# A change to a kernel

A Trainium2 kernel in raw Bass. Each change is traced through the code before it is run; then its result is given, and at the end why.

## The inputs

The reference program's inputs, by name, type and shape:

~~~text
L0_attn_X: float32 [8, 256, 128]
L0_attn_ln1_w: float32 [2, 128]
L0_attn_ln1_b: float32 [2, 128]
L0_attn_ln2_w: float32 [2, 128]
L0_attn_ln2_b: float32 [2, 128]
L0_attn_WQ: float32 [2, 8, 128, 16]
L0_attn_WK: float32 [2, 8, 128, 16]
L0_attn_WV: float32 [2, 8, 128, 16]
L0_attn_gn_w: float32 [2, 128]
L0_attn_gn_b: float32 [2, 128]
L0_attn_WG: float32 [2, 128, 128]
L0_attn_WO: float32 [2, 128, 128]
L0_attn_ffn_w1: float32 [2, 128, 512]
L0_attn_ffn_b1: float32 [2, 512]
L0_attn_ffn_w2: float32 [2, 512, 128]
L0_attn_ffn_b2: float32 [2, 128]
L0_ffn_w_gate: int32 [384, 128]
L0_ffn_w_up: int32 [384, 128]
L0_ffn_w_down: int32 [128, 384]
~~~

## The kernel

This version passes the check below. Parts that the changes do not touch are left out, as marked.

~~~python
from contextlib import ExitStack
import numpy as np
import concourse.bass as bass
from concourse import mybir
F32 = mybir.dt.float32
I32 = mybir.dt.int32
ALU = mybir.AluOpType
ACT = mybir.ActivationFunctionType
AX_X = mybir.AxisListType.X
P = 128
B, S, D = 8, 256, 128
L, H = 2, 8
HD = D // H
FFN = 512
HID = 384
T = S // P
G = 4
NF = FFN // P
NS = HID // P
EPS = 1e-5
QSCALE = float(np.float32(1.0 / 127.0))
LAST_LAG = 3
N_ITER = B + LAST_LAG
LOOP_START = LAST_LAG + 1
LN1W, LN1B, LN2W, LN2B, GNB, B1 = 0, L, 2 * L, 3 * L, 4 * L, 5 * L
NVEC = 5 * L + L * NF
def constants():
    half = HD // 2
    pos = np.arange(S, dtype=np.float64)
    scale = ((np.arange(0, HD, 2) + 0.4 * HD) / (1.4 * HD))[None, :] ** (pos / 64)[:, None]
    ang = pos[:, None] * (1.0 / 10000.0 ** (np.arange(half, dtype=np.float64) / half))[None, :]
    gamma = 1.0 - np.exp(np.linspace(np.log(1.0 / 32), np.log(1.0 / 64), H))
    sign = np.tile([-1.0, 1.0], half)
# ... lines 34 to 50 left out
IDENT, CAUSAL, SAMEHEAD, HEADMEAN, EVENODD = 0, P, 2 * P, 3 * P, 3 * P + H
NMASK = 3 * P + H + 2
def retention_kernel(nc, x, ln1_w, ln1_b, ln2_w, ln2_b, WQ, WK, WV, gn_w, gn_b, WG, WO,
# ... lines 54 to 56 left out
    with ctx:
        def sb(name, shape, dt=F32):
            return ctx.enter_context(nc.sbuf_tensor(name, shape, dt))
        def sem(name):
            return ctx.enter_context(nc.semaphore(name))
        def sem2(name):
            return [sem(f"{name}{s}") for s in range(L)]
# ... lines 64 to 90 left out
        nrm = [sb(f"nrm{s}", [P, T, D]) for s in range(L)]
        xT = [sb(f"xT{s}", [P, S]) for s in range(L)]
# ... lines 93 to 118 left out
        SC = ctx.enter_context(nc.psum_tensor("SC", [P, G, 512], F32))
        A = [ctx.enter_context(nc.psum_tensor(f"A{s}", [P, 512], F32)) for s in range(L)]
        F = [ctx.enter_context(nc.psum_tensor(f"F{k}", [P, 512], F32)) for k in range(2)]
# ... lines 122 to 130 left out
        x_turned, xT_ready, qkv_done, g_done, rot_parts, qk_ready, v_ready, g_ready = (
            sem2(n) for n in ("x_turned", "xT_ready", "qkv_done", "g_done", "rot_parts", "qk_ready", "v_ready", "g_ready"))
        qk_turned, qkT_ready, state_done, scores_done, state_ready, y_done, yT_ready, ysq_ready = (
            sem2(n) for n in ("qk_turned", "qkT_ready", "state_done", "scores_done", "state_ready", "y_done", "yT_ready", "ysq_ready"))
        gvar_done, gvar_ready, grstd_ready, grstd_turned, grstdT_ready, grstd_spread, ys_ready, z_ready, o_done, yres_ready = (
            sem2(n) for n in ("gvar_done", "gvar_ready", "grstd_ready", "grstd_turned", "grstdT_ready", "grstd_spread",
                              "ys_ready", "z_ready", "o_done", "yres_ready"))
        scores_first, scores_second = sem2("scores_first"), sem2("scores_second")
        yb_ready, y_turned, y2T_ready, ffn2_done, x1_ready = (
            sem2(n) for n in ("yb_ready", "y_turned", "y2T_ready", "ffn2_done", "ffn_out"))
        ffn1_done = [[sem(f"ffn1_done{s}_{k}") for k in range(2)] for s in range(L)]
        h_ready = [[sem(f"h_ready{s}_{k}") for k in range(2)] for s in range(L)]
        xn_kept, s_turned, snT_ready, down_done, side_ready, ybx_ready, stored = (
            sem(n) for n in ("xn_kept", "s_turned", "snT_ready", "down_done", "side_ready", "ybx_ready", "stored"))
        gu_done = [sem(f"gu_done{k}") for k in range(NS)]
        sg_ready = [sem(f"sg_ready{k}") for k in range(NS)]
        sh_ready = [sem(f"sh_ready{k}") for k in range(NS)]
        def on(j):
            return not isinstance(j, int) or 0 <= j < B
        def wait(eng, s, value):
            if isinstance(value, int):
                if value > 0:
                    eng.wait_ge(s, value)
            else:
                eng.wait_ge(s, value)
        def passed(eng, s, j):
            wait(eng, s, j + 1)
        def bank_free(eng, *users):
            for s, j in users:
                if on(j):
                    passed(eng, s, j)
                    return
        def run(eng, iteration):
            for i in range(LOOP_START):
                iteration(i)
            with eng.Fori(LOOP_START, B - 1) as i:
                iteration(i)
            for i in range(B - 1, N_ITER):
                iteration(i)
        col = lambda k: vcol[:, k:k + 1]
        ident = msk[:, IDENT:IDENT + P]
        vp_flat = [vpad[s][:, :, :, :, :].rearrange("p t g a k -> p t g (a k)") for s in range(L)]
        def v_heads(s, t):
            v = vpad[s][:, t, :, :, :]
            return v[:, :, 0::3, :]
        SIDE_BANK = [1, 0, 0]
        FFN_BANK = [[1, 0], [0, 1]]
        MASK_ORDER = [[(2, 3), (0, 1)], [(0, 1), (2, 3)]]
        def tiles_of(buf, j):
            return buf[:, bass.ds(j * T, T), :]
        def tile_of(buf, j):
            return lambda t: buf[:, bass.ds(j * T + t, 1), :].rearrange("p a d -> p (a d)")
        block = ctx.enter_context(nc.Block())
        @block.sync
        def _(sp):
# ... lines 186 to 194 left out
            for k, W in enumerate((w_gate, w_up)):
                sp.dma_start(qint[k][:, :, :], W.rearrange("(n p) d -> p n d", p=P)).then_inc(ld_q, 16)
            sp.dma_start(qint[2][:, :, :], w_down.rearrange("p (n q) -> p n q", n=NS)).then_inc(ld_q, 16)
            for s in range(L):
                sp.dma_start(gw[s][:, :], gn_w[s:s + 1, :].partition_broadcast(T * H)).then_inc(ld_gw[s], 16)
            for k, W in enumerate((WQ, WK, WV)):
                sp.dma_start(wqkv[1][:, k, :, :], W[1].rearrange("h d k -> d h k")).then_inc(ld_qkv[1], 16)
            o_v = out.rearrange("b (t p) d -> p (b t) d", p=P)
            def iteration(i):
                j = i - 3
                if on(j):
                    passed(sp, x1_ready[1], j)
                    sp.dma_start(o_v[:, bass.ds(j * T, T), :], osb[:, :, :]).then_inc(stored, 16)
            run(sp, iteration)
            sp.wait_ge(stored, 16 * B)
        @block.scalar
        def _(act):
            act.dma_start(wg[0][:, :], WG[0]).then_inc(ld_wg[0], 16)
            act.dma_start(wo[0][:, :], WO[0]).then_inc(ld_wo[0], 16)
            act.dma_start(xall[:, T:, :], x.rearrange("b (t p) d -> p (b t) d", p=P)[:, T:, :]).then_inc(ld_x, 16)
            act.dma_start(spr[:, :, :], spread.rearrange("p (t d) -> p t d", t=T)).then_inc(ld_spr, 16)
            for s in range(L):
                act.dma_start(w1[s][:, :], ffn_w1[s]).then_inc(ld_w1[s], 16)
                act.dma_start(w2[s][:, :, :], ffn_w2[s].rearrange("(n p) d -> p n d", p=P)).then_inc(ld_w2[s], 16)
                act.dma_start(b2[s][:, :], ffn_b2[s:s + 1, :].partition_broadcast(P)).then_inc(ld_b2[s], 16)
            act.dma_start(wg[1][:, :], WG[1]).then_inc(ld_wg[1], 16)
            act.dma_start(wo[1][:, :], WO[1]).then_inc(ld_wo[1], 16)
            def x_affine(s, j):
                passed(act, x_turned[s], j)
                wait(act, g_done[s], j)
                nc.scalar.activation(xT[s][:, :], A[s][:, 0:S], ACT.Identity, bias=col(LN1B + s),
                                     scale=col(LN1W + s)).then_inc(xT_ready[s], 1)
            def keep_xn(j):
                passed(act, ln_done[0], j)
                nc.scalar.activation(tiles_of(lin[0], j), xn[:, :, :], ACT.Copy).then_inc(xn_kept, 1)
            def gate(s, j):
                passed(act, g_done[s], j)
                wait(act, z_ready[s], j)
                nc.scalar.activation(gT[s][:, :], A[s][:, 0:S], ACT.Silu).then_inc(g_ready[s], 1)
            def values(s, j):
                passed(act, rot_parts[s], j)
                wait(act, y_done[s], j)
                for t in range(T):
                    v = nc.scalar.activation(v_heads(s, t), SC[:, 2 * s + t, 2 * D:3 * D].rearrange(
                        "p (g a k) -> p g a k", g=G, a=2), ACT.Copy)
                v.then_inc(v_ready[s], 1)
            def qk_evacuate(s, j):
                passed(act, qk_turned[s], j)
                wait(act, y_done[s], j)
                nc.scalar.activation(qT[s][:, :], A[s][:, 0:S], ACT.Copy)
                for r in range(2):
                    k = nc.scalar.activation(kT[s][:, r, :], A[s][:, S:2 * S], ACT.Identity,
                                             scale=msk[:, EVENODD + r:EVENODD + r + 1])
                k.then_inc(qkT_ready[s], 1)
            def y_evacuate(s, j):
                passed(act, y_done[s], j)
                wait(act, ys_ready[s], j)
                nc.scalar.activation(yT[s][:, :], A[s][:, 0:S], ACT.Copy).then_inc(yT_ready[s], 1)
                wait(act, gvar_done[s], j)
                nc.scalar.activation(ysq[s][:, :], A[s][:, 0:S], ACT.Square).then_inc(ysq_ready[s], 1)
            def y_affine(s, j):
                passed(act, y_turned[s], j)
                wait(act, ffn1_done[s][1], j)
                nc.scalar.activation(y2T[s][:, :], F[s][:, 0:S], ACT.Identity, bias=col(LN2B + s),
                                     scale=col(LN2W + s)).then_inc(y2T_ready[s], 1)
            def ffn_silu(s, k, j):
                wait(act, ffn2_done[s], j)
                passed(act, ffn1_done[s][k], j)
                for r in range(2):
                    n = 2 * k + r
                    h = nc.scalar.activation(hT[s][:, n, :], F[FFN_BANK[s][k]][:, r * S:(r + 1) * S], ACT.Silu,
                                             bias=col(B1 + s * NF + n))
                h.then_inc(h_ready[s][k], 1)
            def side_input(j):
                passed(act, s_turned, j)
                wait(act, gu_done[NS - 1], j)
                nc.scalar.activation(snT[:, :], F[1][:, 0:S], ACT.Copy).then_inc(snT_ready, 1)
            def side_silu(k, j):
                passed(act, gu_done[k], j)
                wait(act, sh_ready[k], j)
                nc.scalar.activation(sg[:, k, :], F[SIDE_BANK[k]][:, 0:S], ACT.Silu).then_inc(sg_ready[k], 1)
            def iteration(i):
                j0, j1, j2, j3 = i, i - 1, i - 2, i - 3
                if on(j0):
                    x_affine(0, j0)
                    side_input(j0)
                    gate(0, j0)
                    keep_xn(j0)
                if on(j1):
                    y_affine(0, j1)
                if on(j0):
                    values(0, j0)
                if on(j3):
                    y_evacuate(1, j3)
                if on(j1):
                    ffn_silu(0, 0, j1)
                    ffn_silu(0, 1, j1)
                if on(j0):
                    side_silu(0, j0)
                    qk_evacuate(0, j0)
                    side_silu(1, j0)
                    side_silu(2, j0)
                if on(j2):
                    x_affine(1, j2)
                    gate(1, j2)
                if on(j3):
                    y_affine(1, j3)
                if on(j2):
                    values(1, j2)
                if on(j0):
                    y_evacuate(0, j0)
                if on(j3):
                    ffn_silu(1, 0, j3)
                    ffn_silu(1, 1, j3)
                if on(j2):
                    qk_evacuate(1, j2)
            act.wait_ge(vec_ready, 1)
            act.wait_ge(pad_ready, 1)
            run(act, iteration)
        @block.gpsimd
        def _(pool):
            nc.gpsimd.memset(half[:, :], -0.5)
            nc.gpsimd.memset(eps[:, :], EPS).then_inc(half_ready, 1)
            for s in range(L):
                last = nc.gpsimd.memset(vpad[s][:, :, :, :, :], 0.0)
            last.then_inc(pad_ready, 1)
            pool.wait_ge(half_ready, 1)
            def ln_root(k, j):
                passed(pool, ln_mv[k], j)
                nc.gpsimd.tensor_tensor(ve[k][:, :], mv[k][:, :, 1], eps[:, :], ALU.add).then_inc(ln_eps[k], 1)
                passed(pool, ln_eps[k], j)
                wait(pool, ln_done[k], j)
                nc.gpsimd.tensor_tensor(rs[k][:, :], ve[k][:, :], half[:, 0:T], ALU.pow).then_inc(ln_rstd[k], 1)
            def rotate_sum(s, j):
                passed(pool, rot_parts[s], j)
                wait(pool, state_done[s], j)
                nc.gpsimd.tensor_tensor(qk[s][:, :, :], rcos[s][:, :, :], rsin[s][:, :, :], ALU.add).then_inc(qk_ready[s], 1)
            def group_root(s, j):
                passed(pool, gvar_ready[s], j)
                wait(pool, grstd_turned[s], j)
                nc.gpsimd.tensor_tensor(grs[s][:, :], gve[s][:, :], half[:, :], ALU.pow).then_inc(grstd_ready[s], 1)
            def residual_plus_bias(s, j):
                passed(pool, yres_ready[s], j)
                wait(pool, x1_ready[s], j)
                nc.gpsimd.tensor_tensor(yb[s][:, :, :], yres[s][:, :, :],
                                        b2[s][:, :].unsqueeze(1).broadcast_to([P, T, D]), ALU.add).then_inc(yb_ready[s], 1)
                if s == L - 1:
                    passed(pool, yb_ready[s], j)
                    passed(pool, side_ready, j)
                    nc.gpsimd.tensor_tensor(ybx[:, :, :], yb[s][:, :, :], tiles_of(xall, j),
                                            ALU.add).then_inc(ybx_ready, 1)
            def iteration(i):
                j0, j1, j2, j3 = i, i - 1, i - 2, i - 3
                if on(j0):
                    rotate_sum(0, j0)
                if on(j1):
                    residual_plus_bias(0, j1)
                if on(j3):
                    group_root(1, j3)
                if on(j1):
                    ln_root(2, j1)
                if on(j3):
                    ln_root(4, j3)
                if on(j2):
                    rotate_sum(1, j2)
                if on(i + 1):
                    ln_root(0, i + 1)
                if on(j0):
                    group_root(0, j0)
                if on(i + 1):
                    ln_root(1, i + 1)
                if on(j3):
                    residual_plus_bias(1, j3)
                if on(j0):
                    ln_root(3, j0)
            pool.wait_ge(ld_b2[0], 16)
            pool.wait_ge(ld_b2[1], 16)
            ln_root(0, 0)
            ln_root(1, 0)
            run(pool, iteration)
        @block.vector
        def _(dve):
            def ln_statistics(k, src, j):
                wait(dve, ln_eps[k], j)
                if not isinstance(j, int):
                    passed(dve, ld_x, j)
                for t in range(T):
                    b = nc.vector.bn_stats(st[k][:, t, :], src(t))
                b.then_inc(ln_stats[k], 1)
                dve.wait_ge(ld_x, 32)
                passed(dve, ln_stats[k], j)
                for t in range(T):
                    b = nc.vector.bn_aggr(mv[k][:, t, :], st[k][:, t, :])
                b.then_inc(ln_mv[k], 1)
            def ln_normalise(k, dst, src, j):
                passed(dve, ln_rstd[k], j)
                for t in range(T):
                    b = nc.vector.tensor_scalar(dst[:, t, :], src(t), mv[k][:, t, 0:1], rs[k][:, t:t + 1],
                                                ALU.subtract, ALU.mult)
                b.then_inc(ln_done[k], 1)
            def tile(buf):
                return lambda t: buf[:, t, :]
            def input_stats(j):
                ln_statistics(0, tile_of(xall, j), j)
            def input_norm(j):
                if not (isinstance(j, int) and j == 0):
                    passed(dve, s_turned, j - 1)
                    passed(dve, xn_kept, j - 1)
                ln_normalise(0, xn, tile_of(xall, j), j)
            def ln1_stats(s, j):
                if s == 1:
                    dve.wait_ge(ld_x, 32)
                passed(dve, [ln_done[0], x1_ready[0]][s], j)
                ln_statistics(1 + s, tile(xn) if s == 0 else tile_of(lin[s], j), j)
            def ln1_norm(s, j):
                wait(dve, x_turned[s], j)
                ln_normalise(1 + s, nrm[s], tile(xn) if s == 0 else tile_of(lin[s], j), j)
            def rotate(s, j):
                passed(dve, qkv_done[s], j)
                wait(dve, qk_ready[s], j)
                q = SC[:, 2 * s:2 * s + 2, 0:2 * D]
                nc.vector.tensor_tensor(rcos[s][:, :, :], q, rot[:, 0, :, :], ALU.mult)
                for t in range(T):
                    pairs = SC[:, 2 * s + t, 0:2 * D].rearrange("p (n a) -> p n a", a=2)[:, :, ::-1]
                    r = nc.vector.tensor_tensor(rsin[s][:, t, :].rearrange("p (n a) -> p n a", a=2), pairs,
                                                rot[:, 1, t, :].rearrange("p (n a) -> p n a", a=2), ALU.mult)
                r.then_inc(rot_parts[s], 1)
            def mask_state(s, j):
                passed(dve, state_done[s], j)
                wait(dve, y_done[s], j)
                nc.vector.tensor_tensor(stm[s][:, :], A[s][:, 0:D], msk[:, SAMEHEAD:SAMEHEAD + P],
                                        ALU.mult).then_inc(state_ready[s], 1)
            def mask_scores(s, k, j):
                if k == 0:
                    passed(dve, scores_done[s], j)
                    wait(dve, y_done[s], j)
                causal = msk[:, CAUSAL:CAUSAL + P].unsqueeze(1).broadcast_to([P, 2 * T, P])
                for g in MASK_ORDER[s][k]:
                    m = nc.vector.tensor_tensor(sc[s][:, g, :, :], SC[:, g, :].rearrange("p (a n) -> p a n", n=P),
                                                causal, ALU.mult)
                m.then_inc([scores_first, scores_second][k][s], 1)
            def group_variance(s, j):
                passed(dve, gvar_done[s], j)
                wait(dve, grstd_ready[s], j)
                nc.vector.tensor_scalar(gve[s][:, :], A[s][:, 0:T * H], EPS, None, ALU.add).then_inc(gvar_ready[s], 1)
            def group_rstd(s, j):
                passed(dve, grstd_turned[s], j)
                wait(dve, grstd_spread[s], j)
                nc.vector.tensor_copy(grT[s][:, :], A[s][0:T * H, 0:P]).then_inc(grstdT_ready[s], 1)
            def gate_y(s, j):
                passed(dve, grstd_spread[s], j)
                passed(dve, yT_ready[s], j)
                nc.vector.tensor_tensor(ys[s][:, :], A[s][:, 0:S], yT[s][:, :], ALU.mult).then_inc(ys_ready[s], 1)
                passed(dve, ys_ready[s], j)
                passed(dve, g_ready[s], j)
                wait(dve, o_done[s], j)
                nc.vector.scalar_tensor_tensor(out=zT[s][:, :], in0=ys[s][:, :], scalar=col(GNB + s), in1=gT[s][:, :],
                                               op0=ALU.add, op1=ALU.mult).then_inc(z_ready[s], 1)
            def add_residual(s, j):
                passed(dve, o_done[s], j)
                if s == 0:
                    passed(dve, xn_kept, j)
                wait(dve, yb_ready[s], j)
                nc.vector.tensor_tensor(yres[s][:, :, :], A[s][:, 0:S].rearrange("p (t d) -> p t d", t=T),
                                        tiles_of(lin[s], j), ALU.add).then_inc(yres_ready[s], 1)
            def ln2_stats(s, j):
                passed(dve, yres_ready[s], j)
                ln_statistics(3 + s, tile(yres[s]), j)
            def ln2_norm(s, j):
                wait(dve, y_turned[s], j)
                ln_normalise(3 + s, nrm2[s], tile(yres[s]), j)
            def layer0_out(j):
                passed(dve, ffn2_done[0], j)
                passed(dve, yb_ready[0], j)
                nc.vector.tensor_tensor(tiles_of(lin[1], j), F[1][:, 0:S].rearrange("p (t d) -> p t d", t=T),
                                        yb[0][:, :, :], ALU.add).then_inc(x1_ready[0], 1)
            def layer1_out(j):
                passed(dve, ffn2_done[1], j)
                passed(dve, ybx_ready, j)
                if on(j - 1):
                    wait(dve, stored, 16 * j)
                nc.vector.tensor_tensor(osb[:, :, :], F[1][:, 0:S].rearrange("p (t d) -> p t d", t=T),
                                        ybx[:, :, :], ALU.add).then_inc(x1_ready[1], 1)
            def side_product(k, j):
                passed(dve, sg_ready[k], j)
                wait(dve, down_done, j)
                nc.vector.tensor_tensor(sh[:, k, :], F[SIDE_BANK[k]][:, S:2 * S], sg[:, k, :], ALU.mult).then_inc(sh_ready[k], 1)
            def side_out(j):
                passed(dve, down_done, j)
                nc.vector.tensor_tensor(tiles_of(xall, j), F[0][:, 0:S].rearrange("p (t d) -> p t d", t=T),
                                        tiles_of(xall, j), ALU.add).then_inc(side_ready, 1)
            def side_weights():
                dve.wait_ge(ld_q, 48)
                for k in range(3):
                    q = nc.vector.tensor_scalar(qflt[k][:, :, :], qint[k][:, :, :], QSCALE, None, ALU.mult)
                q.then_inc(qflt_ready, 1)
            def side_weights_out():
                dve.wait_ge(sw_turned, 1)
                for k in range(2):
                    nc.vector.tensor_copy(sw[k][:, :, :], SC[:, 2 + k, 0:NS * P].rearrange("p (n q) -> p n q", n=NS))
                nc.vector.tensor_copy(sw[2][:, :, :], F[0][:, 0:NS * P].rearrange("p (n q) -> p n q", n=NS)).then_inc(sw_ready, 1)
            def centre_values(s):
                dve.wait_ge(ld_qkv[s], 48)
                nc.vector.tensor_reduce(vmean[s][:, :], wqkv[s][:, 2, :, :], AX_X, ALU.add).then_inc(wv_sum[s], 1)
                dve.wait_ge(wv_sum[s], 1)
                nc.vector.tensor_scalar(vmean[s][:, :], vmean[s][:, :], -1.0 / HD, None, ALU.mult).then_inc(wv_mean[s], 1)
                dve.wait_ge(wv_mean[s], 1)
                nc.vector.tensor_tensor(wqkv[s][:, 2, :, :], wqkv[s][:, 2, :, :],
                                        vmean[s][:, :].unsqueeze(2).broadcast_to([P, H, HD]), ALU.add).then_inc(wv_ready[s], 1)
            def spread_weights(s):
                dve.wait_ge(ld_gw[s], 16)
                nc.vector.tensor_tensor(gspread[s][:, :, :], spr[:, :, :],
                                        gw[s][:, :].unsqueeze(1).broadcast_to([T * H, T, D]), ALU.mult).then_inc(gspread_ready[s], 1)
            def iteration(i):
                j0, j1, j2, j3 = i, i - 1, i - 2, i - 3
                if on(j1):
                    ln2_norm(0, j1)
                if on(j0):
                    rotate(0, j0)
                if isinstance(i, int) and i == 0:
                    side_weights_out()
                if on(i + 1):
                    input_stats(i + 1)
                if on(j3):
                    group_variance(1, j3)
                if on(j0):
                    side_product(0, j0)
                    side_product(1, j0)
                    mask_state(0, j0)
                if on(j3):
                    group_rstd(1, j3)
                if on(j1):
                    layer0_out(j1)
                    ln1_stats(1, j1)
                if on(j3):
                    gate_y(1, j3)
                if on(j0):
                    side_product(2, j0)
                    mask_scores(0, 0, j0)
                if on(j3):
                    add_residual(1, j3)
                    ln2_stats(1, j3)
                if on(j0):
                    mask_scores(0, 1, j0)
                if on(j1):
                    ln1_norm(1, j1)
                if on(j3):
                    ln2_norm(1, j3)
                if on(j2):
                    rotate(1, j2)
                if on(i + 1):
                    input_norm(i + 1)
                    ln1_stats(0, i + 1)
                if on(j0):
                    group_variance(0, j0)
                    side_out(j0)
                if on(j2):
                    mask_state(1, j2)
                if on(i + 1):
                    ln1_norm(0, i + 1)
                if on(j0):
                    group_rstd(0, j0)
                if on(j3):
                    layer1_out(j3)
                if on(j0):
                    gate_y(0, j0)
                if on(j2):
                    mask_scores(1, 0, j2)
                if on(j0):
                    add_residual(0, j0)
                    ln2_stats(0, j0)
                if on(j2):
                    mask_scores(1, 1, j2)
            dve.wait_ge(ld_x, 32)
            input_stats(0)
            dve.wait_ge(vec_turned, 1)
            nc.vector.tensor_copy(vcol[:, :], A[0][:, 0:NVEC]).then_inc(vec_ready, 1)
            input_norm(0)
            ln1_stats(0, 0)
            ln1_norm(0, 0)
            centre_values(0)
            dve.wait_ge(ld_spr, 16)
            spread_weights(0)
            side_weights()
            spread_weights(1)
            centre_values(1)
            dve.wait_ge(ld_rot, 16)
            run(dve, iteration)
        @block.tensor
        def _(pe):
            mm = nc.tensor.matmul
            def x_turn(s, j):
                passed(pe, ln_done[1 + s], j)
                bank_free(pe, (yres_ready[s], j - 1))
                for t in range(T):
                    m = nc.tensor.transpose(A[s][:, t * P:(t + 1) * P], nrm[s][:, t, :], ident)
                m.then_inc(x_turned[s], 1)
            def project(s, j):
                passed(pe, xT_ready[s], j)
                for t in range(T):
                    m = mm(SC[:, 2 * s + t, 0:3 * D], xT[s][:, t * P:(t + 1) * P],
                           wqkv[s][:, :, :, :].rearrange("p c h k -> p (c h k)"), start=True, stop=True)
                m.then_inc(qkv_done[s], 1)
                mm(A[s][:, 0:S], wg[s][:, :], xT[s][:, :], start=True, stop=True).then_inc(g_done[s], 1)
            def qk_turn(s, j):
                passed(pe, qk_ready[s], j)
                passed(pe, g_ready[s], j)
                for c in range(2):
                    for t in range(T):
                        m = nc.tensor.transpose(A[s][:, (c * T + t) * P:(c * T + t + 1) * P],
                                                qk[s][:, t, c * D:(c + 1) * D], ident)
                m.then_inc(qk_turned[s], 1)
            def state(s, j):
                passed(pe, qkT_ready[s], j)
                passed(pe, v_ready[s], j)
                mm(A[s][:, 0:D], qk[s][:, 0, D:2 * D], v_heads(s, 0), start=True, stop=True).then_inc(state_done[s], 1)
            def scores(s, r, t, j):
                for g in range(G):
                    rows = slice(32 * g, 32 * g + 32)
                    m = mm(SC[:, g, (r * T + t) * P:(r * T + t + 1) * P], kT[s][rows, r, t * P:(t + 1) * P],
                           qT[s][rows, t * P:(t + 1) * P], start=True, stop=True)
                if (r, t) == (1, T - 1):
                    m.then_inc(scores_done[s], 1)
            def attend(s, j):
                passed(pe, scores_first[s], j)
                passed(pe, scores_second[s], j)
                passed(pe, state_ready[s], j)
                for r in range(2):
                    for t in range(T):
                        for g in range(G):
                            head = vp_flat[s][:, t, g, 32 * r:32 * r + 32]
                            mm(A[s][32 * g:32 * g + 32, t * P:(t + 1) * P], head, sc[s][:, g, r * T + t, :],
                               start=(r == 0 and t == 0), stop=(r == 1 and t == 0), skip_group_check=True)
                mm(A[s][:, P:2 * P], stm[s][:, :], qT[s][:, P:2 * P], start=False, stop=True,
                   skip_group_check=True).then_inc(y_done[s], 1)
            def variance(s, j):
                passed(pe, ysq_ready[s], j)
                for t in range(T):
                    m = mm(A[s][:, t * H:(t + 1) * H], ysq[s][:, t * P:(t + 1) * P], msk[:, HEADMEAN:HEADMEAN + H],
                           start=True, stop=True)
                m.then_inc(gvar_done[s], 1)
            def rstd_turn(s, j):
                passed(pe, grstd_ready[s], j)
                nc.tensor.transpose(A[s][0:T * H, 0:P], grs[s][:, :], ident).then_inc(grstd_turned[s], 1)
            def rstd_spread(s, j):
                passed(pe, grstdT_ready[s], j)
                for t in range(T):
                    m = mm(A[s][:, t * P:(t + 1) * P], gspread[s][:, t, :], grT[s][:, :], start=True, stop=True)
                m.then_inc(grstd_spread[s], 1)
            def project_out(s, j):
                passed(pe, z_ready[s], j)
                for t in range(T):
                    m = mm(A[s][:, t * P:(t + 1) * P], zT[s][:, t * P:(t + 1) * P], wo[s][:, :], start=True, stop=True)
                m.then_inc(o_done[s], 1)
            def y_turn(s, j):
                passed(pe, ln_done[3 + s], j)
                for t in range(T):
                    m = nc.tensor.transpose(F[s][:, t * P:(t + 1) * P], nrm2[s][:, t, :], ident)
                m.then_inc(y_turned[s], 1)
            def ffn_in(s, k, j):
                for r in range(2):
                    n = 2 * k + r
                    m = mm(F[FFN_BANK[s][k]][:, r * S:(r + 1) * S], w1[s][:, n * P:(n + 1) * P], y2T[s][:, :], start=True, stop=True)
                m.then_inc(ffn1_done[s][k], 1)
            def ffn_out(s, t, j):
                passed(pe, h_ready[s][0], j)
                passed(pe, h_ready[s][1], j)
                for n in range(NF):
                    m = mm(F[1][:, t * P:(t + 1) * P], hT[s][:, n, t * P:(t + 1) * P], w2[s][:, n, :],
                           start=(n == 0), stop=(n == NF - 1))
                if t == T - 1:
                    m.then_inc(ffn2_done[s], 1)
            def side_turn(j):
                passed(pe, ln_done[0], j)
                for t in range(T):
                    m = nc.tensor.transpose(F[1][:, t * P:(t + 1) * P], xn[:, t, :], ident)
                m.then_inc(s_turned, 1)
            def side_in(k, j):
                passed(pe, snT_ready, j)
                b = F[SIDE_BANK[k]]
                mm(b[:, 0:S], sw[0][:, k, :], snT[:, :], start=True, stop=True)
                mm(b[:, S:2 * S], sw[1][:, k, :], snT[:, :], start=True, stop=True).then_inc(gu_done[k], 1)
            def side_down(j):
                for k in range(NS):
                    passed(pe, sh_ready[k], j)
                for t in range(T):
                    for k in range(NS):
                        m = mm(F[0][:, t * P:(t + 1) * P], sh[:, k, t * P:(t + 1) * P], sw[2][:, k, :],
                               start=(k == 0), stop=(k == NS - 1))
                m.then_inc(down_done, 1)
            def side_weights():
                pe.wait_ge(qflt_ready, 1)
                for k in range(3):
                    b = [SC[:, 2, :], SC[:, 3, :], F[0][:, :]][k]
                    for n in range(NS):
                        m = nc.tensor.transpose(b[:, n * P:(n + 1) * P], qflt[k][:, n, :], ident)
                m.then_inc(sw_turned, 1)
                pe.wait_ge(sw_ready, 1)
            def iteration(i):
                j0, j1, j2, j3 = i, i - 1, i - 2, i - 3
                if on(j0):
                    x_turn(0, j0)
                    bank_free(pe, (x1_ready[1], j3 - 1), (x1_ready[0], j1 - 1), (sh_ready[0], j0 - 1))
                    side_turn(j0)
                    bank_free(pe, (scores_first[1], j3), (scores_second[0], j0 - 1))
                    project(0, j0)
                if isinstance(i, int) and i == 0:
                    side_weights()
                if on(j1):
                    bank_free(pe, (side_ready, j0 - 1))
                    y_turn(0, j1)
                if on(j3):
                    attend(1, j3)
                if on(j1):
                    passed(pe, y2T_ready[0], j1)
                    bank_free(pe, (snT_ready, j0), (x1_ready[1], j3 - 1))
                    ffn_in(0, 0, j1)
                    ffn_in(0, 1, j1)
                if on(j3):
                    variance(1, j3)
                if on(j0):
                    bank_free(pe, (h_ready[0][0], j1), (snT_ready, j0))
                    side_in(0, j0)
                    qk_turn(0, j0)
                    bank_free(pe, (h_ready[0][1], j1), (side_ready, j0 - 1))
                    side_in(1, j0)
                    state(0, j0)
                    bank_free(pe, (scores_second[1], j3), (scores_second[0], j0 - 1))
                    scores(0, 0, 0, j0)
                if on(j1):
                    bank_free(pe, (sh_ready[0], j0), (h_ready[0][0], j1))
                    ffn_out(0, 0, j1)
                if on(j0):
                    scores(0, 0, 1, j0)
                if on(j1):
                    ffn_out(0, 1, j1)
                if on(j3):
                    rstd_turn(1, j3)
                if on(j0):
                    scores(0, 1, 0, j0)
                if on(j3):
                    rstd_spread(1, j3)
                if on(j0):
                    bank_free(pe, (sh_ready[1], j0))
                    side_in(2, j0)
                    scores(0, 1, 1, j0)
                if on(j3):
                    project_out(1, j3)
                if on(j2):
                    x_turn(1, j2)
                    bank_free(pe, (scores_first[0], j0), (scores_second[1], j3))
                    project(1, j2)
                if on(j3):
                    bank_free(pe, (x1_ready[0], j1), (x1_ready[1], j3 - 1))
                    y_turn(1, j3)
                if on(j0):
                    attend(0, j0)
                if on(j3):
                    passed(pe, y2T_ready[1], j3)
                    bank_free(pe, (sh_ready[2], j0), (h_ready[0][1], j1), (h_ready[1][0], j3 - 1))
                    ffn_in(1, 0, j3)
                    ffn_in(1, 1, j3)
                if on(j0):
                    variance(0, j0)
                if on(j2):
                    qk_turn(1, j2)
                if on(j0):
                    bank_free(pe, (h_ready[1][0], j3), (sh_ready[2], j0))
                    side_down(j0)
                if on(j2):
                    state(1, j2)
                    bank_free(pe, (scores_second[0], j0), (scores_second[1], j3))
                    scores(1, 0, 0, j2)
                if on(j3):
                    ffn_out(1, 0, j3)
                if on(j2):
                    scores(1, 0, 1, j2)
                if on(j3):
                    ffn_out(1, 1, j3)
                if on(j0):
                    rstd_turn(0, j0)
                if on(j2):
                    scores(1, 1, 0, j2)
                if on(j0):
                    rstd_spread(0, j0)
                if on(j2):
                    scores(1, 1, 1, j2)
                if on(j0):
                    project_out(0, j0)
            pe.wait_ge(ld_msk, 16)
            pe.wait_ge(ld_vec, 16 * 6)
            nc.tensor.transpose(A[0][:, 0:NVEC], vrow[:, :], msk[0:NVEC, IDENT:IDENT + NVEC]).then_inc(vec_turned, 1)
            pe.wait_ge(vec_ready, 1)
            for s in range(L):
                pe.wait_ge(ld_wg[s], 16)
                pe.wait_ge(ld_wo[s], 16)
                pe.wait_ge(ld_w1[s], 16)
                pe.wait_ge(ld_w2[s], 16)
# ... lines 793 to 795 left out
_INS = ["L0_attn_X", "L0_attn_ln1_w", "L0_attn_ln1_b", "L0_attn_ln2_w", "L0_attn_ln2_b", "L0_attn_WQ", "L0_attn_WK",
        "L0_attn_WV", "L0_attn_gn_w", "L0_attn_gn_b", "L0_attn_WG", "L0_attn_WO", "L0_attn_ffn_w1", "L0_attn_ffn_b1",
        "L0_attn_ffn_w2", "L0_attn_ffn_b2", "L0_ffn_w_gate", "L0_ffn_w_up", "L0_ffn_w_down"]
def kernel(**inputs):
# ... lines 800 to 804 left out
    for name, a in given:
        arrays[f"in_{name}"] = a
        args.append(nc.dram_tensor(f"in_{name}", a.shape, mybir.dt.from_np(a.dtype), kind="ExternalInput").ap())
    out = nc.dram_tensor("out", (B, S, D), F32, kind="ExternalOutput").ap()
# ... lines 809 to 812 left out
~~~

## The check

Each version is built for the chip and then run in the instruction-level simulator with its race detector on. The run must end, and the outputs must be finite and agree with the reference within bounds. A version can fail by a data race, a semaphore race, a deadlock, NaN or inf, wrong values, a read of memory that it has not written, or a refusal by the build. The simulator fills memory that was never written with NaN and refuses most reads of bytes that still belong to an earlier tile.

## Change 1, to the kernel above

~~~diff
--- before.py
+++ after.py
@@ -19,7 +19,7 @@
 NS = HID // P
 EPS = 1e-5
 QSCALE = float(np.float32(1.0 / 127.0))
-LAST_LAG = 3
+LAST_LAG = 2
 N_ITER = B + LAST_LAG
 LOOP_START = LAST_LAG + 1
 LN1W, LN1B, LN2W, LN2B, GNB, B1 = 0, L, 2 * L, 3 * L, 4 * L, 5 * L
@@ -201,7 +201,7 @@
                 sp.dma_start(wqkv[1][:, k, :, :], W[1].rearrange("h d k -> d h k")).then_inc(ld_qkv[1], 16)
             o_v = out.rearrange("b (t p) d -> p (b t) d", p=P)
             def iteration(i):
-                j = i - 3
+                j = i - 2
                 if on(j):
                     passed(sp, x1_ready[1], j)
                     sp.dma_start(o_v[:, bass.ds(j * T, T), :], osb[:, :, :]).then_inc(stored, 16)
@@ -222,7 +222,7 @@
             def x_affine(s, j):
                 passed(act, x_turned[s], j)
                 wait(act, g_done[s], j)
-                nc.scalar.activation(xT[s][:, :], A[s][:, 0:S], ACT.Identity, bias=col(LN1B + s),
+                nc.scalar.activation(xT[s][:, :], F[s][:, 0:S], ACT.Identity, bias=col(LN1B + s),
                                      scale=col(LN1W + s)).then_inc(xT_ready[s], 1)
             def keep_xn(j):
                 passed(act, ln_done[0], j)
@@ -274,18 +274,18 @@
                 wait(act, sh_ready[k], j)
                 nc.scalar.activation(sg[:, k, :], F[SIDE_BANK[k]][:, 0:S], ACT.Silu).then_inc(sg_ready[k], 1)
             def iteration(i):
-                j0, j1, j2, j3 = i, i - 1, i - 2, i - 3
+                j0, j1, j2 = i, i - 1, i - 2
                 if on(j0):
                     x_affine(0, j0)
                     side_input(j0)
                     gate(0, j0)
                     keep_xn(j0)
+                if on(j2):
+                    y_evacuate(1, j2)
                 if on(j1):
                     y_affine(0, j1)
                 if on(j0):
                     values(0, j0)
-                if on(j3):
-                    y_evacuate(1, j3)
                 if on(j1):
                     ffn_silu(0, 0, j1)
                     ffn_silu(0, 1, j1)
@@ -294,20 +294,20 @@
                     qk_evacuate(0, j0)
                     side_silu(1, j0)
                     side_silu(2, j0)
-                if on(j2):
-                    x_affine(1, j2)
-                    gate(1, j2)
-                if on(j3):
-                    y_affine(1, j3)
-                if on(j2):
-                    values(1, j2)
+                if on(j1):
+                    x_affine(1, j1)
+                    gate(1, j1)
                 if on(j0):
                     y_evacuate(0, j0)
-                if on(j3):
-                    ffn_silu(1, 0, j3)
-                    ffn_silu(1, 1, j3)
-                if on(j2):
-                    qk_evacuate(1, j2)
+                if on(j2):
+                    y_affine(1, j2)
+                if on(j1):
+                    values(1, j1)
+                if on(j2):
+                    ffn_silu(1, 0, j2)
+                    ffn_silu(1, 1, j2)
+                if on(j1):
+                    qk_evacuate(1, j1)
             act.wait_ge(vec_ready, 1)
             act.wait_ge(pad_ready, 1)
             run(act, iteration)
@@ -344,27 +344,27 @@
                     nc.gpsimd.tensor_tensor(ybx[:, :, :], yb[s][:, :, :], tiles_of(xall, j),
                                             ALU.add).then_inc(ybx_ready, 1)
             def iteration(i):
-                j0, j1, j2, j3 = i, i - 1, i - 2, i - 3
+                j0, j1, j2 = i, i - 1, i - 2
                 if on(j0):
                     rotate_sum(0, j0)
                 if on(j1):
                     residual_plus_bias(0, j1)
-                if on(j3):
-                    group_root(1, j3)
+                if on(j2):
+                    group_root(1, j2)
                 if on(j1):
                     ln_root(2, j1)
-                if on(j3):
-                    ln_root(4, j3)
-                if on(j2):
-                    rotate_sum(1, j2)
+                if on(j2):
+                    ln_root(4, j2)
+                if on(j1):
+                    rotate_sum(1, j1)
                 if on(i + 1):
                     ln_root(0, i + 1)
                 if on(j0):
                     group_root(0, j0)
                 if on(i + 1):
                     ln_root(1, i + 1)
-                if on(j3):
-                    residual_plus_bias(1, j3)
+                if on(j2):
+                    residual_plus_bias(1, j2)
                 if on(j0):
                     ln_root(3, j0)
             pool.wait_ge(ld_b2[0], 16)
@@ -506,7 +506,7 @@
                 nc.vector.tensor_tensor(gspread[s][:, :, :], spr[:, :, :],
                                         gw[s][:, :].unsqueeze(1).broadcast_to([T * H, T, D]), ALU.mult).then_inc(gspread_ready[s], 1)
             def iteration(i):
-                j0, j1, j2, j3 = i, i - 1, i - 2, i - 3
+                j0, j1, j2 = i, i - 1, i - 2
                 if on(j1):
                     ln2_norm(0, j1)
                 if on(j0):
@@ -515,56 +515,56 @@
                     side_weights_out()
                 if on(i + 1):
                     input_stats(i + 1)
-                if on(j3):
-                    group_variance(1, j3)
+                if on(j2):
+                    group_variance(1, j2)
                 if on(j0):
                     side_product(0, j0)
                     side_product(1, j0)
                     mask_state(0, j0)
-                if on(j3):
-                    group_rstd(1, j3)
+                if on(j2):
+                    group_rstd(1, j2)
                 if on(j1):
                     layer0_out(j1)
                     ln1_stats(1, j1)
-                if on(j3):
-                    gate_y(1, j3)
+                if on(j2):
+                    gate_y(1, j2)
+                if on(j1):
+                    ln1_norm(1, j1)
                 if on(j0):
                     side_product(2, j0)
                     mask_scores(0, 0, j0)
-                if on(j3):
-                    add_residual(1, j3)
-                    ln2_stats(1, j3)
+                if on(j2):
+                    add_residual(1, j2)
+                    ln2_stats(1, j2)
                 if on(j0):
                     mask_scores(0, 1, j0)
-                if on(j1):
-                    ln1_norm(1, j1)
-                if on(j3):
-                    ln2_norm(1, j3)
-                if on(j2):
-                    rotate(1, j2)
+                if on(j2):
+                    ln2_norm(1, j2)
+                if on(j1):
+                    rotate(1, j1)
                 if on(i + 1):
                     input_norm(i + 1)
                     ln1_stats(0, i + 1)
                 if on(j0):
                     group_variance(0, j0)
                     side_out(j0)
-                if on(j2):
-                    mask_state(1, j2)
+                if on(j1):
+                    mask_state(1, j1)
                 if on(i + 1):
                     ln1_norm(0, i + 1)
                 if on(j0):
                     group_rstd(0, j0)
-                if on(j3):
-                    layer1_out(j3)
+                if on(j2):
+                    layer1_out(j2)
                 if on(j0):
                     gate_y(0, j0)
-                if on(j2):
-                    mask_scores(1, 0, j2)
+                if on(j1):
+                    mask_scores(1, 0, j1)
                 if on(j0):
                     add_residual(0, j0)
                     ln2_stats(0, j0)
-                if on(j2):
-                    mask_scores(1, 1, j2)
+                if on(j1):
+                    mask_scores(1, 1, j1)
             dve.wait_ge(ld_x, 32)
             input_stats(0)
             dve.wait_ge(vec_turned, 1)
@@ -585,9 +585,8 @@
             mm = nc.tensor.matmul
             def x_turn(s, j):
                 passed(pe, ln_done[1 + s], j)
-                bank_free(pe, (yres_ready[s], j - 1))
-                for t in range(T):
-                    m = nc.tensor.transpose(A[s][:, t * P:(t + 1) * P], nrm[s][:, t, :], ident)
+                for t in range(T):
+                    m = nc.tensor.transpose(F[s][:, t * P:(t + 1) * P], nrm[s][:, t, :], ident)
                 m.then_inc(x_turned[s], 1)
             def project(s, j):
                 passed(pe, xT_ready[s], j)
@@ -595,6 +594,7 @@
                     m = mm(SC[:, 2 * s + t, 0:3 * D], xT[s][:, t * P:(t + 1) * P],
                            wqkv[s][:, :, :, :].rearrange("p c h k -> p (c h k)"), start=True, stop=True)
                 m.then_inc(qkv_done[s], 1)
+                bank_free(pe, (yres_ready[s], j - 1))
                 mm(A[s][:, 0:S], wg[s][:, :], xT[s][:, :], start=True, stop=True).then_inc(g_done[s], 1)
             def qk_turn(s, j):
                 passed(pe, qk_ready[s], j)
@@ -691,27 +691,30 @@
                 m.then_inc(sw_turned, 1)
                 pe.wait_ge(sw_ready, 1)
             def iteration(i):
-                j0, j1, j2, j3 = i, i - 1, i - 2, i - 3
-                if on(j0):
+                j0, j1, j2 = i, i - 1, i - 2
+                if on(j0):
+                    bank_free(pe, (side_ready, j0 - 1))
                     x_turn(0, j0)
-                    bank_free(pe, (x1_ready[1], j3 - 1), (x1_ready[0], j1 - 1), (sh_ready[0], j0 - 1))
+                    bank_free(pe, (x1_ready[1], j2 - 1), (x1_ready[0], j1 - 1), (sh_ready[0], j0 - 1))
                     side_turn(j0)
-                    bank_free(pe, (scores_first[1], j3), (scores_second[0], j0 - 1))
+                if on(j1):
+                    project_out(0, j1)
+                if on(j0):
+                    bank_free(pe, (scores_first[1], j2), (scores_second[0], j0 - 1))
                     project(0, j0)
                 if isinstance(i, int) and i == 0:
                     side_weights()
-                if on(j1):
-                    bank_free(pe, (side_ready, j0 - 1))
+                if on(j2):
+                    attend(1, j2)
+                if on(j1):
+                    bank_free(pe, (xT_ready[0], j0), (side_ready, j0 - 1))
                     y_turn(0, j1)
-                if on(j3):
-                    attend(1, j3)
-                if on(j1):
                     passed(pe, y2T_ready[0], j1)
-                    bank_free(pe, (snT_ready, j0), (x1_ready[1], j3 - 1))
+                    bank_free(pe, (snT_ready, j0), (x1_ready[1], j2 - 1))
                     ffn_in(0, 0, j1)
                     ffn_in(0, 1, j1)
-                if on(j3):
-                    variance(1, j3)
+                if on(j2):
+                    variance(1, j2)
                 if on(j0):
                     bank_free(pe, (h_ready[0][0], j1), (snT_ready, j0))
                     side_in(0, j0)
@@ -719,7 +722,7 @@
                     bank_free(pe, (h_ready[0][1], j1), (side_ready, j0 - 1))
                     side_in(1, j0)
                     state(0, j0)
-                    bank_free(pe, (scores_second[1], j3), (scores_second[0], j0 - 1))
+                    bank_free(pe, (scores_second[1], j2), (scores_second[0], j0 - 1))
                     scores(0, 0, 0, j0)
                 if on(j1):
                     bank_free(pe, (sh_ready[0], j0), (h_ready[0][0], j1))
@@ -728,59 +731,57 @@
                     scores(0, 0, 1, j0)
                 if on(j1):
                     ffn_out(0, 1, j1)
-                if on(j3):
-                    rstd_turn(1, j3)
+                if on(j2):
+                    rstd_turn(1, j2)
                 if on(j0):
                     scores(0, 1, 0, j0)
-                if on(j3):
-                    rstd_spread(1, j3)
+                if on(j2):
+                    rstd_spread(1, j2)
                 if on(j0):
                     bank_free(pe, (sh_ready[1], j0))
                     side_in(2, j0)
                     scores(0, 1, 1, j0)
-                if on(j3):
-                    project_out(1, j3)
-                if on(j2):
-                    x_turn(1, j2)
-                    bank_free(pe, (scores_first[0], j0), (scores_second[1], j3))
-                    project(1, j2)
-                if on(j3):
-                    bank_free(pe, (x1_ready[0], j1), (x1_ready[1], j3 - 1))
-                    y_turn(1, j3)
+                if on(j1):
+                    x_turn(1, j1)
+                if on(j2):
+                    project_out(1, j2)
+                if on(j1):
+                    bank_free(pe, (scores_first[0], j0), (scores_second[1], j2))
+                    project(1, j1)
                 if on(j0):
                     attend(0, j0)
-                if on(j3):
-                    passed(pe, y2T_ready[1], j3)
-                    bank_free(pe, (sh_ready[2], j0), (h_ready[0][1], j1), (h_ready[1][0], j3 - 1))
-                    ffn_in(1, 0, j3)
-                    ffn_in(1, 1, j3)
+                if on(j2):
+                    bank_free(pe, (x1_ready[0], j1), (x1_ready[1], j2 - 1))
+                    y_turn(1, j2)
+                    passed(pe, y2T_ready[1], j2)
+                    bank_free(pe, (sh_ready[2], j0), (h_ready[0][1], j1), (h_ready[1][0], j2 - 1))
+                    ffn_in(1, 0, j2)
+                    ffn_in(1, 1, j2)
                 if on(j0):
                     variance(0, j0)
-                if on(j2):
-                    qk_turn(1, j2)
-                if on(j0):
-                    bank_free(pe, (h_ready[1][0], j3), (sh_ready[2], j0))
+                if on(j1):
+                    qk_turn(1, j1)
+                if on(j0):
+                    bank_free(pe, (h_ready[1][0], j2), (sh_ready[2], j0))
                     side_down(j0)
-                if on(j2):
-                    state(1, j2)
-                    bank_free(pe, (scores_second[0], j0), (scores_second[1], j3))
-                    scores(1, 0, 0, j2)
-                if on(j3):
-                    ffn_out(1, 0, j3)
-                if on(j2):
-                    scores(1, 0, 1, j2)
-                if on(j3):
-                    ffn_out(1, 1, j3)
+                if on(j1):
+                    state(1, j1)
+                    bank_free(pe, (scores_second[0], j0), (scores_second[1], j2))
+                    scores(1, 0, 0, j1)
+                if on(j2):
+                    ffn_out(1, 0, j2)
+                if on(j1):
+                    scores(1, 0, 1, j1)
+                if on(j2):
+                    ffn_out(1, 1, j2)
                 if on(j0):
                     rstd_turn(0, j0)
-                if on(j2):
-                    scores(1, 1, 0, j2)
+                if on(j1):
+                    scores(1, 1, 0, j1)
                 if on(j0):
                     rstd_spread(0, j0)
-                if on(j2):
-                    scores(1, 1, 1, j2)
-                if on(j0):
-                    project_out(0, j0)
+                if on(j1):
+                    scores(1, 1, 1, j1)
             pe.wait_ge(ld_msk, 16)
             pe.wait_ge(ld_vec, 16 * 6)
             nc.tensor.transpose(A[0][:, 0:NVEC], vrow[:, :], msk[0:NVEC, IDENT:IDENT + NVEC]).then_inc(vec_turned, 1)
~~~

### Trace

1. Hunks in order.
 - `LAST_LAG` 3→2: `N_ITER`=10, `LOOP_START`=3. The unrolled trips are i=0..2 and 7..9, with `Fori` covering 3..6.
 - SP: the store takes j=i-2.
 - `x_affine` reads F[s] instead of A[s].
 - ACT, Pool and DVE: layer 1 front moves from lag 2 to lag 1, layer 1 back from 3 to 2, with some reordering.
 - `x_turn` writes F[s] and loses the `yres_ready` wait. `project` gains that wait before its A[s] matmul.
 - PE: `project_out(0)` moves to the next trip as j1, a `side_ready` wait precedes `x_turn(0)`, and the bank waits are relabelled.

2. F[0] on PE in a middle trip, i=5: `x_turn(0,5)`, `y_turn(0,4)`, `ffn_in(0,1,4)`, `side_in(1,5)`, `side_in(2,5)`, `ffn_in(1,0,3)`, `side_down(5)`. Does `x_turn(0,5)` overwrite a bank still being read? Its last user was `side_down(4)`, read by `side_out(4)`. `bank_free(pe, (side_ready, j0 - 1))` waits for count 5, which that read supplies. The reader of the new data is `x_affine(0,5)`, and `project(0,5)` passes `xT_ready[0]` before `y_turn(0,4)`; the named `(xT_ready[0], j0)` wait says it again.

3. The rest of F[0]. `ffn_in(0,1)` follows `y2T_ready[0]`; `side_in(1)` follows `h_ready[0][1]`; `side_in(2)` follows `sh_ready[1]`; `ffn_in(1,0)` follows `sh_ready[2]`; `side_down` follows `h_ready[1][0]`. Each count is the last reader's.

4. F[1] at i=5: `side_turn(5)`, `ffn_in(0,0,4)`, `side_in(0,5)`, `ffn_out(0,4)`, `x_turn(1,4)`, `y_turn(1,3)`, `ffn_in(1,1,3)`, `ffn_out(1,3)`. `x_turn(1,4)` has no `bank_free`. Can it overwrite what `layer0_out(4)` reads? It passes `ln_done[2]`=5. That comes from `ln1_norm(1,4)`, which needs `ln_rstd[2]`, then `ln_mv[2]`, then `ln1_stats(1,4)`, whose first line passes `x1_ready[0]`=5, the completion of `layer0_out(4)`. The chain closes through semaphores.

5. `y_turn(1,3)` names only `x1_ready[0]`, while `x_turn(1,4)` is now the previous tenant. `project(1,4)` lies between them and begins with `passed(pe, xT_ready[s], j)`, so `x_affine(1,4)` has finished. `side_turn(5)` waits for `x1_ready[1]` at j2-1=2, which is `layer1_out(2)` of the trip before; that is the last read of F[1] there.

6. A[0]: `attend(0,i)`, `variance`, `rstd_turn`, `rstd_spread`, then `project_out(0,i)` in trip i+1, then the gate matmul of `project(0,i+1)`. The removed wait reappears just before that matmul: `bank_free(pe, (yres_ready[s], j - 1))`. For s=0 at i=5 this is `add_residual(0,4)`. `project_out` itself passes `z_ready[0]`, after `gate_y` has read the bank. For A[1], `project_out(1,3)` precedes `project(1,4)`, which waits for `yres_ready[1]` of 3. A `vcol` copy from A[0] is guarded by `pe.wait_ge(vec_ready, 1)`.

7. Does the late `project_out(0)` deadlock with DVE? DVE trip i blocks in `add_residual(0,i)` until PE trip i+1 reaches `project_out(0,i)`. Before it PE needs `side_ready` of i, `ln_done[1]` and `ln_done[0]` of i+1, and `x1_ready[1]` of i-2. DVE issues `input_norm(i+1)`, `side_out(i)`, `ln1_norm(0,i+1)` and `layer1_out(i-2)` before `add_residual(0,i)`. Then `scores_first[1]`, needed by `project(0,i+1)`, is also ahead of it. `scores_second[1]` comes after, but only `attend(1)` needs it, later on PE. No cycle there.

8. Pool at the end of trip i waits in `ln_root(3,i)` for `ln2_stats(0,i)`. What `layer1_out(i-2)` needs, `residual_plus_bias(1,i-2)`, stands ahead of it. Its `side_ready` count is old.

9. ACT order against PE. `y_evacuate(1,j2)` now precedes `y_affine(0,j1)`, and on PE `attend(1)` precedes `y_turn(0)`. `y_evacuate(0)` precedes `y_affine(1)`, and `attend(0)` precedes `y_turn(1)`. `x_affine(1)` follows `side_silu(2)`, whose input `side_in(2)` precedes `x_turn(1)`. `values(1,j1)` needs `rotate(1,j1)`, which stands after `ln2_norm(1,j2)`; that needs `project_out(1,j2)`, issued before `project(1,j1)`. ACT then does `ffn_silu(1)`, and `qk_evacuate(1)` supplies `state(1)`, which PE runs after `side_down`. These agree.

10. DVE order: `ln1_norm(1,j1)` after `gate_y(1,j2)`. Pool gives `group_root(1,j2)` before `ln_root(2,j1)`, matching `group_variance(1)` before `ln1_stats(1)`. `gate_y(1,j2)` needs `rstd_spread(1,j2)`, ahead of `x_turn(1,j1)` on PE. `gate(1,j2)` was done a trip earlier.

11. SC banks. `MASK_ORDER[0][0]` covers banks 2,3, so `scores_first[0]` frees what `project(1,j1)` writes. `MASK_ORDER[1][0]` covers 0,1, so `scores_first[1]` of j2 frees what `project(0)` writes. Full `scores` wait for the other layer's `scores_second`, and `state` has already passed `v_ready` and `qkT_ready`.

12. First trips. At i=0, `side_weights` writes F[0] after `project(0,0)` passed `xT_ready[0]`. At i=1, `side_turn` falls to `sh_ready[0]` of 0. At i=2 it falls to `x1_ready[0]` of 0; the later `x_turn(1,0)` in F[1] was covered by `project(1,0)`. At i=3, j2-1=0, so every loop index is valid.

13. Last trips. At i=8, j0 is off: `y_turn(0,7)` falls to `side_ready` of 7, `ffn_in(0,·,7)` to `x1_ready[1]` of 5, `project(1,7)` to `scores_second[1]` of 6, `ffn_in(1,0,6)` to `h_ready[0][1]` of 7. `project_out(0,7)` runs, releasing DVE trip 7. At i=9, `y_turn(1,7)` takes `x1_ready[1]` of 6 and `ffn_in(1,0,7)` takes `h_ready[1][0]` of 6. SP stores j=7, and `16 * B`=128 is reached.

14. SBUF reuse under shorter lag: `kT`, `vpad`, `sc`, `stm` of layer 1 wait for `y_done[1]` of j1 counts, supplied by `attend(1,j2)` earlier in the trip. `zT[0]` waits for `o_done[0]`; `osb` for `stored`; `xT` for `g_done`. `yres[0]` is rewritten after `o_done`, past `y_turn(0)` of the previous item.

15. Accumulation bits: the Trainium skill's PSUM page says a starting matmul clears its whole bank in the quadrants written. Do moved transposes break an open group in F? `x_turn(1)` comes after `ffn_out(0,1)` has stopped; `x_turn(0)` after `side_down`. In A[0], `attend`'s group closes before `variance`. No open sum is cut. The new operand is an fp32 transpose into PSUM and an ACT read of 256 columns, same shape as before.

16. No fault found. The riskiest access is `x_turn(1,j1)` into F[1] without a bank wait, closed by `passed(dve, [ln_done[0], x1_ready[0]][s], j)` through `ln_done[2]`. Omitted set-up lines hold nothing this rests on. The forecast is a pass.

Verdict before the run: it passes the check (chance of passing: 90 in 100).

### Result

The version passed the check.

## Why change 1 passed

A near version failed with a data race:

~~~text
PsumBankConflict: PSUM bank conflict (core 0): Activation READ(F1) and the earlier PE WRITE(F1) both use PSUM bank 7, partitions 0-31, and nothing orders them: the earlier instruction is PE instruction #5 and engine Activation is only synchronized with PE instructions through #3.
Prior Instruction I-1543 :  PE Matmult out=[dt.float32@F1_set+128:[[512, 128], [1, 128]]] in=[dt.float32@msk_set:[[394, 128], [1, 128]], dt.float32@xn_set+128:[[256, 128], [1, 128]]] start_tensor_calc=True stop_tensor_calc=True is_transpose=True tile_size=(128, 128) tile_position=(0, 0)  update:S[s_turned]++1
[cut]
~~~

From that version to this one:

~~~diff
--- before.py
+++ after.py
@@ -223,5 +223,5 @@
                 passed(act, x_turned[s], j)
                 wait(act, g_done[s], j)
-                nc.scalar.activation(xT[s][:, :], F[1][:, S:2 * S], ACT.Identity, bias=col(LN1B + s),
+                nc.scalar.activation(xT[s][:, :], F[s][:, 0:S], ACT.Identity, bias=col(LN1B + s),
                                      scale=col(LN1W + s)).then_inc(xT_ready[s], 1)
             def keep_xn(j):
@@ -587,5 +587,5 @@
                 passed(pe, ln_done[1 + s], j)
                 for t in range(T):
-                    m = nc.tensor.transpose(F[1][:, S + t * P:S + (t + 1) * P], nrm[s][:, t, :], ident)
+                    m = nc.tensor.transpose(F[s][:, t * P:(t + 1) * P], nrm[s][:, t, :], ident)
                 m.then_inc(x_turned[s], 1)
             def project(s, j):
@@ -694,6 +694,7 @@
                 j0, j1, j2 = i, i - 1, i - 2
                 if on(j0):
+                    bank_free(pe, (side_ready, j0 - 1))
+                    x_turn(0, j0)
                     bank_free(pe, (x1_ready[1], j2 - 1), (x1_ready[0], j1 - 1), (sh_ready[0], j0 - 1))
-                    x_turn(0, j0)
                     side_turn(j0)
                 if on(j1):
@@ -707,5 +708,5 @@
                     attend(1, j2)
                 if on(j1):
-                    bank_free(pe, (side_ready, j0 - 1))
+                    bank_free(pe, (xT_ready[0], j0), (side_ready, j0 - 1))
                     y_turn(0, j1)
                     passed(pe, y2T_ready[0], j1)
~~~

The easiest place to break is the start of a trip: `x_turn(0, j0)`, then `side_turn(j0)`, while ACT runs `x_affine(0, j0)`. The PE counts `x_affine` waits for are `x_turned` of its own item and `g_done` of the item before; nothing holds `side_turn` until that read ends. Safety comes from the banks: `x_turn(0)` writes `F[s][:, t * P:(t + 1) * P]`, which is F[0], `x_affine` reads `F[s][:, 0:S]`, and `side_turn` writes F[1].

In the near version both lines used columns S to 2S of F[1]. I-1543, with `xn` as input and `s_turned` as update, is the second transpose of `side_turn`, in columns 128 to 255 of F[1]. The columns differ but the bank is the same. The message has ACT ordered only through PE #3, with the write at #5; the Activation read is `x_affine(0)`, since every other ACT read of F[1] in that trip comes after `side_input` has passed `s_turned`. The deciding rule is in the message, and the Trainium skill's PSUM page agrees: engines must be kept apart by bank and quadrant, not by address.

The move gives F[0] one more user. `bank_free(pe, (side_ready, j0 - 1))` before `x_turn(0, j0)` waits for `side_out`, and `project(0)` passes `xT_ready[0]` before PE writes F[0] again. For layer 1, `project(1)` passes `xT_ready[1]` before `y_turn(1)`, and `ln_done[2]` reaches back to `x1_ready[0]`.

On a chip. No chip run of this version is shown, and a pass in the simulator leaves that open.

The trace in hindsight. The forecast was right. Steps 2 and 4 decided it: they put `x_turn(0,5)` in F[0] and `side_turn(5)` in F[1], and step 2 follows `x_affine(0,5)` to `project(0,5)`. The trace does not name the `side_turn` against `x_affine` pair.

Step 7 is false in "only `attend(1)` needs it": `scores_second[1]` of that item is also waited for by `bank_free(pe, (scores_second[1], j2), (scores_second[0], j0 - 1))` before `scores(0, 0, 0, j0)`. That wait too stands after `project_out(0)` on PE, so the step's conclusion holds. Step 4 is off in "whose first line passes `x1_ready[0]`": for layer 1 `ln1_stats` first waits for `ld_x` and passes `x1_ready[0]` next, which leaves its chain intact.

The pass settles the deadlock question of steps 7 to 10 in the simulator.

To carry over. When a PE result moves to another PSUM bank, check which bank the next PE writes use while the reader may still be running: disjoint columns of one bank do not separate two engines.
